# A change to a kernel

A Trainium2 kernel in raw Bass for eight cores. Each change is traced through the code before it is run; then its result is given, and at the end why.

## The inputs

From the reference program:

~~~python
kernel_name = 'mk_seq_preln_d1_jaxref_2048_43f538'
~~~

The reference program's inputs, by name, type and shape, before any split over the cores:

~~~text
L0_attn_x: float32 [4, 2048, 2048]
L0_attn_w_dq: float32 [2048, 768]
L0_attn_g_q: float32 [768]
L0_attn_w_uq: float32 [768, 3072]
L0_attn_w_dkv: float32 [2048, 512]
L0_attn_w_kr: float32 [2048, 64]
L0_attn_g_kv: float32 [512]
L0_attn_w_uk: float32 [512, 2048]
L0_attn_w_uv: float32 [512, 2048]
L0_attn_w_o: float32 [2048, 2048]
L0_ffn_wq_gate: int32 [5632, 2048]
L0_ffn_s_gate: float32 [5632]
L0_ffn_wq_up: int32 [5632, 2048]
L0_ffn_s_up: float32 [5632]
L0_ffn_wq_down: int32 [2048, 5632]
L0_ffn_s_down: float32 [2048]
~~~

## The kernel

This version passes the check below. Parts that the changes do not touch are left out, as marked.

~~~python
import math
import numpy as np
import ml_dtypes
import concourse.bass as bass
import concourse.mybir as mybir
from concourse.bass_utils import run_bass_kernel_spmd
F32 = mybir.dt.float32
BF16 = mybir.dt.bfloat16
I32 = mybir.dt.int32
AF = mybir.ActivationFunctionType
ALU = mybir.AluOpType
AX = mybir.AxisListType
S = 2048
DM = 2048
H = 16
NOPE = 128
RD = 64
VD = 128
QL = 768
KVL = 512
HID = 5632
NQ = 1024
NT = 16
SCALE = float(1.0 / math.sqrt(192.0))
LN_EPS = 1e-5
RMS_EPS = 1e-6
# ... lines 27 to 40 stand in the diff
C_LO = float(np.float64(2 * np.pi) - np.float64(C_HI) - np.float64(np.float32(C_MID)))
INV2PI = float(1.0 / (2 * np.pi))
LOG1E4_32 = float(np.log(10000.0) / 32.0)
class Count:
# ... lines 45 to 48 left out
    def up(self, *key, by=1):
        self.n += by
        self.table[(self.name,) + key] = self.n
        return self.h, by
    def dma(self, *key):
        return self.up(*key, by=16)
    def also(self, *key):
        self.table[(self.name,) + key] = self.n
    def at(self, *key):
        return self.h, self.table.get((self.name,) + key, 1)
    def now(self):
        return self.h, self.n
class Alloc:
# ... lines 62 to 72 left out
    def sb(self, name, shape, dt, side=None):
        return self.put(name, self.nc.sbuf_tensor("%s__%d" % (name, self.k), shape, dt, side=side))
    def ps(self, name, shape, dt=F32):
        return self.put(name, self.nc.psum_tensor("%s__%d" % (name, self.k), shape, dt))
    def free(self, *names):
        for name in sorted(names, key=lambda n: -self.order[n]):
            self.guards.pop(name).__exit__(None, None, None)
            self.order.pop(name)
class Mem:
    pass
def dram(nc):
    d = Mem()
    def inp(name, shape, dt=F32):
        return nc.dram_tensor(name, shape, dt, kind="ExternalInput").ap()
# ... lines 87 to 98 left out
    d.w_o = inp("w_o", [H * VD, DM])
# ... lines 100 to 104 left out
    d.s_down_b = inp("s_down_b", [128, DM])
    d.y_out = nc.dram_tensor("y", [NQ, DM], F32, kind="ExternalOutput").ap()
    d.x1_scr = nc.dram_tensor("x1_scr", [NQ, DM], F32, kind="Internal").ap()
    return d
def memory(nc):
    al, m = Alloc(nc), Mem()
# ... lines 111 to 118 stand in the diff
    m.epsln = sb("epsln", [128, 1], F32)
    m.epsrms = sb("epsrms", [128, 1], F32)
    m.sgate_c = sb("sgate_c", [128, NH], F32)
    m.sup_c = sb("sup_c", [128, NH], F32)
    m.pos = sb("pos", [128, NT], F32)
    m.second = sb("second", [128, 1], F32)
    m.invf = sb("invf", [128, 32], F32)
    m.invfr = sb("invfr", [128, 32], F32)
    m.st = [sb("st%d" % i, [128, 32], F32) for i in range(3)]
    m.st2 = [sb("st2%d" % i, [128, 32], F32) for i in range(2)]
    m.rs = [sb("rs%d" % i, [128, 8], F32) for i in range(2)]
# ... lines 130 to 145 stand in the diff
    m.cqT = at("cqT", [128, 6, NQ], BF16, 84)
    m.cos = at("cos", [128, NT, 32], F32, 96)
    m.sin = at("sin", [128, NT, 32], F32, 98)
    m.wcq = at("wcq", [128, 16, QL], BF16, 100)
    m.wq = [at("wq%d" % i, [128, 6, 1024], BF16, 100 + 12 * i) for i in range(3)]
    m.wuv = at("wuv", [128, 4, H * VD], BF16, 124)
    m.h = [at("h%d" % i, [128, DM], BF16, 164 + 4 * i) for i in range(2)]
    m.hT = [at("hT%d" % i, [128, 16, 128], BF16, 172 + 4 * i) for i in range(2)]
    m.gkv = at("gkv", [128, KVL], F32, 198)
    m.wkvr = at("wkvr", [128, 16, KVL + RD], BF16, 180)
    m.qa = at("qa", [128, 32, 32], F32, 152)
    m.qb = at("qb", [128, 32, 32], F32, 156)
    m.qr = [at("qr%d" % i, [128, H, 2, 32], BF16, 160 + 2 * i) for i in range(2)]
    m.qrs = [at("qrs%d" % i, [128, H, RD], BF16, 164 + 2 * i) for i in range(2)]
# ... lines 160 to 172 stand in the diff
    m.h2 = [at("h2%d" % i, [128, DM], BF16, (80, 196)[i]) for i in range(2)]
    m.gate = [at("gate%d" % i, [128, NQ], BF16, 80 + 2 * i) for i in range(2)]
    m.h2T = at("h2T", [128, 16, NQ], BF16, 84)
    m.ring = [at("ring%d" % i, [128, 2048], BF16, 116 + 4 * i if i < 5 else 192) for i in range(RING)]
    m.act = [at("act%d" % i, [128, NQ], BF16, 2 * i if i < 32 else 136 + 2 * (i - 32)) for i in range(NH)]
    m.sdbc = at("sdbc", [128, DM], F32, 160)
# ... lines 179 to 181 left out
    m.ps_v = [ps("ps_v%d" % i, [128, 512]) for i in range(2)]
    m.ps_cq = ps("ps_cq", [128, 1024])
    m.ps_t = ps("ps_t", [128, 8, 128], BF16)
    al.free("ps_t", "ps_cq", "ps_v1", "ps_v0", "ps_kv", "ps_h")
    m.ps_nq = ps("ps_nq", [128, 1024])
    m.ps_q = [ps("ps_q%d" % i, [128, 512]) for i in range(2)]
    m.ps_qp = ps("ps_qp", [128, 32, 32])
    m.ps_qt = ps("ps_qt", [64, 16, 128], BF16)
    al.free("ps_qt", "ps_qp")
# ... lines 191 to 201 stand in the diff
    m.ps_gate, m.ps_up = [], []
    for i in range(2):
        m.ps_gate.append(ps("ps_gate%d" % i, [128, 1024]))
        m.ps_up.append(ps("ps_up%d" % i, [128, 1024]))
    al.free("ps_gate0", "ps_gate1", "ps_up0", "ps_up1")
    m.ps_y = [ps("ps_y%d" % i, [128, 512]) for i in range(8)]
# ... lines 208 to 224 left out
        self.wo_in = [c("wo_in%d" % i) for i in range(16)]
# ... lines 226 to 239 left out
def head_of(u):
    return u // UNITS
def slot_of(u):
    return 0 if u % UNITS < 8 else 1
def block_of(u):
    return u % UNITS if u % UNITS < 8 else u % UNITS - 8
def first_of(u):
    return u % UNITS in (0, 8)
def last_of(u):
    return u % UNITS in (7, UNITS - 1)
def pass_of(u):
    return 2 * head_of(u) + slot_of(u)
def is_masked(u):
    return slot_of(u) == 0 or block_of(u) >= 8
# ... lines 254 to 266 stand in the diff
        e.dma_start(out=m.x[x_slot(n)][:, :], in_=src[(n % 8) * 128:(n % 8 + 1) * 128, :]).then_inc(*s.x_in[x_slot(n)].dma(n))
    rows(0)
    e.dma_start(out=m.pos[:, :], in_=d.pos).then_inc(*s.pos_in.dma("positions"))
    rows(1)
    e.dma_start(out=m.gkv[:, :], in_=d.g_kv_b).then_inc(*s.gkv_in.dma("g kv"))
    for n in range(2, NT):
# ... lines 273 to 277 left out
        if n == 5:
            for out_t, in_t in ((m.second[:, :], d.second), (m.gq[:, :], d.g_q_b),
                                (m.sgate_c[:, :], d.s_gate_t), (m.sup_c[:, :], d.s_up_t)):
                e.dma_start(out=out_t, in_=in_t).then_inc(*s.small.dma("constants"))
    for h in range(H):
        e.wait_ge(*s.dve.at("bound", h))
        e.dma_start(out=m.qpe[64:65, h, :], in_=m.bnd[h:h + 1, :]).then_inc(*s.bound_in.dma(h))
    sync_second(e, d, m, s)
def gpsimd_program(e, d, m, s):
# ... lines 287 to 293 left out
    for i in range(4):
        e.dma_start(out=m.wkvr[:, 4 * i:4 * i + 4, :], in_=d.w_kvr[:, 4 * i:4 * i + 4, :]).then_inc(*s.wkvr_in[i].dma("kvr"))
    e.wait_ge(*s.pe.at("kv", 0))
    for i in range(4):
        e.dma_start(out=m.wcq[:, 4 * i:4 * i + 4, :], in_=d.w_cq[:, 4 * i:4 * i + 4, :]).then_inc(*s.wcq_in[i].dma("cq"))
    e.wait_ge(*s.pe.at("kv", 5))
    e.dma_start(out=m.wuv[:, :, :], in_=d.w_uv).then_inc(*s.wuv_in.dma("uv"))
    e.wait_ge(*s.pe.at("projected", NT - 1))
    e.dma_start(out=m.wq[0][:, :, :], in_=d.w_uq_pe).then_inc(*s.wq_in[0].dma("pe"))
# ... lines 303 to 308 stand in the diff
        b = t % 2
        e.wait_ge(*s.dve.at("q products", t))
        if t >= 2:
            e.wait_ge(*s.pe.at("q turned", t - 2))
            e.wait_ge(*s.act.at("q pe squares", t - 2))
        e.tensor_tensor(m.qr[b][:, :, 0, :], qa[:, :, 0, :], qb[:, :, 1, :], ALU.subtract).then_inc(*pool.up("q lower", t))
        e.tensor_tensor(m.qr[b][:, :, 1, :], qa[:, :, 1, :], qb[:, :, 0, :], ALU.add).then_inc(*pool.up("q rotated", t))
# ... lines 316 to 348 stand in the diff
    def turn(n):
        t.wait_ge(*s.act.at("h", n))
        if n == 0:
# ... lines 352 to 355 left out
        for c in range(16):
            i = t.transpose(m.ps_h[:, c, :], m.h[n % 2][:, c * 128:(c + 1) * 128], m.iden[:, :])
            if c in (7, 15):
                i.then_inc(*pe.up("turned", n, c // 8))
# ... lines 360 to 384 left out
    def turn_kv(n):
# ... lines 386 to 389 left out
        elif n:
            t.wait_ge(*s.act.at("kvT", n - 1))
# ... lines 392 to 400 left out
    def values(pair, part):
# ... lines 402 to 404 left out
        kc = 2 * pair + part
        for hg in range(4):
# ... lines 407 to 438 left out
    def rotated_part(n):
        if n:
            t.wait_ge(*s.dve.at("q products", n - 1))
        else:
            t.wait_ge(*s.wq_in[0].at("pe"))
            t.wait_ge(*s.dve.at("cqT", NT - 1))
# ... lines 445 to 449 left out
                             m.wq[0][:, c, half * 512:(half + 1) * 512], start=(c == 0), stop=(c == 5))
        i.then_inc(*pe.up("q pe", n))
    def turn_queries(n):
# ... lines 453 to 458 stand in the diff
        i.then_inc(*pe.up("q turned", n))
    def query_head(h):
        if h % 8 == 0:
            t.wait_ge(*s.wq_in[1 + h // 8].at("no", h // 8))
        for n in range(2):
            j = 2 * h + n
            if h < 8:
                if h:
                    t.wait_ge(*(s.act if n else s.dve).at("q", j - 2))
                elif n:
                    t.wait_ge(*s.dve.at("v", 62))
            elif h < 10:
                if h == 8:
                    t.wait_ge(*(s.act if n else s.dve).at("q", j - 2))
                else:
                    t.wait_ge(*s.dve.at("q products", 7))
            else:
                t.wait_ge(*(s.act if n else s.dve).at("q", j - 4))
            for c in range(6):
                i = t.matmul(m.ps_q[n if h < 8 else j % 4][:, :], m.wq[1 + h // 8][:, c, (h % 8) * 128:(h % 8 + 1) * 128],
                             m.cqT[:, c, n * 512:(n + 1) * 512], start=(c == 0), stop=(c == 5))
            i.then_inc(*pe.up("q", j))
# ... lines 481 to 498 stand in the diff
            t.wait_ge(*s.wuk_in[g % 2].at(g))
        for c in range(4):
            i = t.matmul(out, m.wuk[g % 2][:, c, (h % 4) * 128:(h % 4 + 1) * 128], m.kvT[:, c, n * 512:(n + 1) * 512],
# ... lines 502 to 534 stand in the diff
            if i % UNITS == 0:
# ... lines 536 to 543 stand in the diff
                     m.qpe[:, h, sl * 512 + a0:(sl + 1) * 512], start=False, stop=True).then_inc(*pe.up("scores", i))
# ... lines 545 to 577 stand in the diff
    v.memset(m.kpe[64:65, :], 1.0).then_inc(*dve.up("ones row"))
    after()
    v.memset(m.pick[:, 15:16], 1.0).then_inc(*dve.up("pick"))
    v.wait_ge(*s.pool.at("iota mask"))
    v.tensor_scalar(m.iden[:, :], m.idif[:, :], 0.0, None, ALU.is_equal).then_inc(*dve.up("identity"))
    v.wait_ge(*s.act.at("freq"))
    v.wait_ge(*s.pos_in.at("positions"))
    for n in range(NT):
        v.tensor_scalar(m.ta[:, n, :], m.invf[:, :], m.pos[:, n:n + 1], None, ALU.mult).then_inc(*dve.up("angle"))
    after()
    v.tensor_scalar(m.tk[:, :, :], m.ta[:, :, :], INV2PI, None, ALU.mult).then_inc(*dve.up("turns"))
# ... lines 589 to 592 left out
    for part in (C_HI, C_MID, C_LO):
        after()
        v.tensor_scalar(m.t1[:, :, :], m.tk[:, :, :], part, None, ALU.mult).then_inc(*dve.up("part"))
# ... lines 596 to 599 left out
    def stats(n):
# ... lines 601 to 609 left out
        v.reciprocal(st[:, 27:28], st[:, 26:27]).then_inc(*dve.up("rdev", n))
        after()
        v.tensor_scalar(st[:, 28:29], st[:, 24:25], st[:, 27:28], -1.0, ALU.mult, ALU.mult).then_inc(*dve.up("shift", n))
    def turned_left(n):
        v.wait_ge(*s.pe.at("turned", n, 0))
# ... lines 615 to 617 left out
    def kv_rows(n):
        rs = m.rs[n % 2]
        v.wait_ge(*s.act.at("kv dev", n))
        v.reciprocal(rs[:, 4:5], rs[:, 2:3]).then_inc(*dve.up("kv rdev", n))
        after()
        if n >= 2:
            v.wait_ge(*s.pe.at("kv turned", n - 2))
        v.scalar_tensor_tensor(m.kvn[n % 2][:, 0:KVL], kv_bank(m, n)[:, :], rs[:, 4:5], m.gkv[:, :],
                               ALU.mult, ALU.mult).then_inc(*dve.up("kv", n))
    def rotate_key(n):
        v.wait_ge(*(s.act.at("cq dev", n) if n >= 8 else s.pe.at("projected", n)))
        kr = m.ps_cq[:, QL:QL + RD].rearrange("p (two f) -> p two f", two=2)
        v.tensor_tensor(m.ra[:, 0:2, :], kr, m.cos[:, n, :].unsqueeze(1).to_broadcast([128, 2, 32]), ALU.mult).then_inc(*dve.up("k cos", n))
        v.tensor_tensor(m.ra[:, 2:4, :], kr, m.sin[:, n, :].unsqueeze(1).to_broadcast([128, 2, 32]), ALU.mult).then_inc(*dve.up("k sin", n))
        after()
        v.tensor_sub(m.kvn[n % 2][:, KVL:KVL + 32], m.ra[:, 0, :], m.ra[:, 3, :]).then_inc(*dve.up("k lower", n))
        v.tensor_add(m.kvn[n % 2][:, KVL + 32:KVL + 64], m.ra[:, 1, :], m.ra[:, 2, :]).then_inc(*dve.up("k rotated", n))
    def cq_rows(n):
        rs = m.rs[n % 2]
        v.reciprocal(rs[:, 5:6], rs[:, 3:4]).then_inc(*dve.up("cq rdev", n))
        after()
        if n >= 10:
            v.wait_ge(*s.pe.at("cq turned", n - 2))
        v.scalar_tensor_tensor(m.cqn[n % 2][:, :], m.ps_cq[:, 0:QL], rs[:, 5:6], m.gq[:, :],
                               ALU.mult, ALU.mult).then_inc(*dve.up("cq", n))
    def cq_columns(n):
        v.wait_ge(*s.pe.at("cq turned", n))
        v.tensor_copy(m.cqT[:, :, (n - 8) * 128:(n - 7) * 128], m.ps_t[:, 0:6, :]).then_inc(*dve.up("cqT", n))
# ... lines 646 to 652 stand in the diff
    v.wait_ge(*s.gkv_in.at("g kv"))
    v.wait_ge(*s.act.at("trig"))
    v.tensor_mul(m.tk[:, :, :], m.tk[:, :, :], m.t2[:, :, :]).then_inc(*dve.up("half sine"))
    after()
    v.tensor_scalar(m.tk[:, :, :], m.tk[:, :, :], 2.0, None, ALU.mult).then_inc(*dve.up("sine 2"))
    v.tensor_scalar(m.t2[:, :, :], m.t1[:, :, :], -2.0, 1.0, ALU.mult, ALU.add).then_inc(*dve.up("cosine 2"))
# ... lines 659 to 663 left out
    v.tensor_scalar(m.sin[:, :, :], m.t1[:, :, :], 2.0, None, ALU.mult).then_inc(*dve.up("sin"))
    v.tensor_scalar(m.cos[:, :, :], m.t2[:, :, :], -2.0, 1.0, ALU.mult, ALU.add).then_inc(*dve.up("cos"))
    for n in range(8):
# ... lines 667 to 672 left out
        if n == 7:
            v.wait_ge(*s.small.at("constants"))
            v.tensor_scalar(m.mask[64:128, :], m.mdif[64:128, :], 0.0, m.second[64:128, 0:1], ALU.mult, ALU.add).then_inc(*dve.up("mask"))
# ... lines 676 to 702 left out
    def query_sums(n):
        v.wait_ge(*s.act.at("q pe squares", n))
        v.reduce_sum(m.qsf[:, n % 2, :], m.qrs[n % 2][:, :, :], AX.X).then_inc(*dve.up("q pe sums of", n))
        after()
        v.tensor_copy(m.qs[:, n, :], m.qsf[:, n % 2, :]).then_inc(*dve.up("q pe sums", n))
# ... lines 708 to 713 stand in the diff
            v.wait_ge(*s.pool.at("q rotated", n - 1))
        v.tensor_tensor(m.qa[:, :, :], m.ps_qp[:, :, :], m.cos[:, 8 + n, :].unsqueeze(1).to_broadcast([128, 32, 32]),
                        ALU.mult).then_inc(*dve.up("q cos", n))
        v.tensor_tensor(m.qb[:, :, :], m.ps_qp[:, :, :], m.sin[:, 8 + n, :].unsqueeze(1).to_broadcast([128, 32, 32]),
                        ALU.mult).then_inc(*dve.up("q products", n))
# ... lines 719 to 730 stand in the diff
    def bound(h):
        k2, z, r, w = m.kmx[:, 16:17], m.kmx[:, 17:18], m.kmx[:, 18:19], m.kmx[:, 19:20]
# ... lines 733 to 738 stand in the diff
        after()
        v.scalar_tensor_tensor(w, k2, r, z, ALU.mult, ALU.add).then_inc(*dve.up("root", h))
# ... lines 741 to 776 stand in the diff
    copy(m.kvT[:, :, c0:c0 + 256].rearrange("p c (b k) -> p c b k", b=2)[:, :, :, off:off + 64],
         m.ps_t[:, 0:4, :].rearrange("p c (b k) -> p c b k", b=2)).then_inc(*count.up("kvT rows", n))
    copy(m.kpe[0:64, c0:c0 + 256].rearrange("p (b k) -> p b k", b=2)[:, :, off:off + 64],
         m.ps_t[0:64, 4, :].rearrange("p (b k) -> p b k", b=2)).then_inc(*count.up("kvT", n))
def scalar_program(a, d, m, s):
    act = s.act
    def after():
        a.wait_ge(*act.now())
# ... lines 785 to 788 left out
    def deviation(n):
        st = m.st[n % 3]
        a.wait_ge(*s.dve.at("var", n))
        a.activation(st[:, 26:27], st[:, 25:26], AF.Sqrt, bias=m.epsln[:, 0:1]).then_inc(*act.up("dev", n))
    def normalise(n):
        st = m.st[n % 3]
        a.wait_ge(*s.dve.at("shift", n))
        if n >= 2:
            a.wait_ge(*s.pe.at("turned", n - 2, 1))
        a.activation(m.h[n % 2][:, :], m.x[x_slot(n)][:, :], AF.Identity, bias=st[:, 28:29], scale=st[:, 27:28]).then_inc(*act.up("h", n))
    def turned_right(n):
        a.wait_ge(*s.pe.at("turned", n, 1))
        if n >= 2:
            a.wait_ge(*s.pe.at("projected", n - 2))
        a.activation(m.hT[n % 2][:, 8:16, :], m.ps_h[:, 8:16, :], AF.Copy).then_inc(*act.up("hT", n))
    def copy(out, in_):
        return a.activation(out, in_, AF.Copy)
    def kv_root(n):
        rs = m.rs[n % 2]
        a.wait_ge(*s.pe.at("kv", n))
        if n >= 2:
            a.wait_ge(*s.pe.at("kv turned", n - 2))
        a.activation(m.kvn[n % 2][:, 0:KVL], kv_bank(m, n)[:, :], AF.Square, accum_out=rs[:, 0:1]).then_inc(*act.up("kv squares", n))
        after()
        a.activation(rs[:, 2:3], rs[:, 0:1], AF.Sqrt, scale=1.0 / KVL, bias=m.epsrms[:, 0:1]).then_inc(*act.up("kv dev", n))
    def cq_root(n):
        rs = m.rs[n % 2]
        a.wait_ge(*s.pe.at("projected", n))
        if n >= 10:
            a.wait_ge(*s.pe.at("cq turned", n - 2))
        a.activation(m.cqn[n % 2][:, :], m.ps_cq[:, 0:QL], AF.Square, accum_out=rs[:, 1:2]).then_inc(*act.up("cq squares", n))
        after()
        a.activation(rs[:, 3:4], rs[:, 1:2], AF.Sqrt, scale=1.0 / QL, bias=m.epsrms[:, 0:1]).then_inc(*act.up("cq dev", n))
# ... lines 822 to 828 stand in the diff
    deviation(1)
    normalise(1)
    a.wait_ge(*s.dve.at("sine squared"))
    a.activation(m.t2[:, :, :], m.t1[:, :, :], AF.Sqrt, bias=1.0, scale=-1.0).then_inc(*act.up("trig"))
# ... lines 833 to 840 left out
    for n in range(8, NT):
# ... lines 842 to 851 left out
        if n + 2 < NT:
            normalise(n + 2)
        cq_root(n)
        if n >= 10:
            value_rows(j + 5)
# ... lines 857 to 862 stand in the diff
            a.wait_ge(*s.dve.at("q pe sums", n - 2))
        a.activation(m.qrs[n % 2][:, :, :], m.qr[n % 2][:, :, :, :].rearrange("p h two f -> p h (two f)"),
# ... lines 865 to 870 stand in the diff
        a.activation(m.q[:, h, 512:1024], m.ps_q[1 if h < 8 else (2 * h + 1) % 4][:, :], AF.Copy).then_inc(*act.up("q", 2 * h + 1))
        for n in (1, 0):
            if n:
                after()
            else:
                a.wait_ge(*s.dve.at("q", 2 * h))
            if h:
                a.wait_ge(*s.pe.at("q norms", h - 1, n))
            a.activation(m.qsq[n][:, :], m.q[:, h, n * 512:(n + 1) * 512], AF.Square).then_inc(*act.up("q squares", h, n))
    for n in range(8):
        if n:
            rotated_squares(n - 1)
        query_rows(n)
        if n:
            rotated_columns(n - 1)
# ... lines 886 to 903 stand in the diff
            a.wait_ge(*s.pe.at("scores", i))
            if i >= 4:
# ... lines 906 to 919 stand in the diff
            src = (d.wg if i % 2 == 0 else d.wu)[i // 2, :, :]
        else:
            src = d.wd[(i - 2 * NH) // 11, (i - 2 * NH) % 11, :, :]
        e.dma_start(out=m.stg[i % STG][:, :], in_=src).then_inc(*s.stg_in[i % STG].dma(i))
    for tt in range(8):
# ... lines 925 to 928 left out
        else:
            e.wait_ge(*s.pe.at("k", H - 1, 3))
        e.dma_start(out=m.x1t[b][:, :], in_=d.x_own[tt * 128:(tt + 1) * 128, :]).then_inc(*s.xr_in[b].dma("ln2", tt))
# ... lines 932 to 935 left out
def gpsimd_second(e, d, m, s):
    for tt in range(8):
        e.wait_ge(*s.dve.at("x1", tt, 3))
        e.dma_start(out=d.x1_scr[tt * 128:(tt + 1) * 128, :], in_=m.x1t[tt % 2][:, :]).then_inc(*s.x1_out[tt % 2].dma(tt))
    e.wait_ge(*s.pe.at("o", 7, 3))
    e.dma_start(out=m.sdbc[:, :], in_=d.s_down_b).then_inc(*s.s_down_in.dma("s_down"))
# ... lines 942 to 944 left out
    for ds in range(4):
        for tt in range(8):
            i = ds * 8 + tt
            b = i % 4
            if i >= 4:
                e.wait_ge(*s.dve.at("y", i - 4))
                e.dma_start(out=d.y_out[((i - 4) % 8) * 128:((i - 4) % 8 + 1) * 128, (i - 4) // 8 * 512:((i - 4) // 8 + 1) * 512],
                            in_=m.y1[b][:, :]).then_inc(*s.y_out[b].dma(i - 4))
            e.dma_start(out=m.x1r[b][:, :],
                        in_=d.x1_scr[tt * 128:(tt + 1) * 128, ds * 512:(ds + 1) * 512]).then_inc(*s.x1_in[b].dma(i))
    for i in range(28, 32):
        b = i % 4
        e.wait_ge(*s.dve.at("y", i))
        e.dma_start(out=d.y_out[(i % 8) * 128:(i % 8 + 1) * 128, 1536:2048], in_=m.y1[b][:, :]).then_inc(*s.y_out[b].dma(i))
# ... lines 959 to 965 stand in the diff
        t.wait_ge(*s.act.at("ln2 h", tt))
        if tt:
            t.wait_ge(*s.dve.at("h2T", tt - 1))
            t.wait_ge(*s.act.at("h2T", tt - 1))
        for c in range(16):
# ... lines 971 to 988 stand in the diff
        g = 2 * hc + which
        pp = (m.ps_up if which else m.ps_gate)[hc % 2]
# ... lines 991 to 1014 left out
    for ds in range(4):
# ... lines 1016 to 1025 left out
        for tt in range(8):
            if ds:
                t.wait_ge(*s.dve.at("y", (ds - 1) * 8 + tt))
# ... lines 1029 to 1045 left out
        for tt in range(8):
            part(9, 11, tt).then_inc(*pe.up("y", ds * 8 + tt))
        pe.also("used", g0 + 9)
        pe.also("used", g0 + 10)
def vector_second(v, d, m, s):
# ... lines 1051 to 1056 left out
    for tt in range(8):
        b = tt % 2
        st = m.st2[b]
        for ds in range(4):
            v.wait_ge(*s.pe.at("o", tt, ds))
            if ds == 0:
                v.wait_ge(*s.xr_in[b].at("ln2", tt))
            xp = m.x1t[b][:, ds * 512:(ds + 1) * 512]
# ... lines 1065 to 1070 stand in the diff
            h2t_left(v, m, s, tt - 1)
        if tt < AHEAD:
            cast(tt)
        v.wait_ge(*s.act.at("ln2 dev", tt))
        v.reciprocal(st[:, 27:28], st[:, 26:27]).then_inc(*dve.up("ln2 rdev", tt))
        v.wait_ge(*dve.now())
        v.tensor_scalar(st[:, 28:29], st[:, 24:25], st[:, 27:28], -1.0, ALU.mult, ALU.mult).then_inc(*dve.up("ln2 shift", tt))
    h2t_left(v, m, s, 7)
    for hc in range(NH):
# ... lines 1080 to 1083 left out
        v.scalar_tensor_tensor(m.act[hc][:, :], m.ps_up[hc % 2][:, :], m.sup_c[:, hc:hc + 1], m.gate[hc % 2][:, :],
                               ALU.mult, ALU.mult).then_inc(*dve.up("act", hc))
    v.wait_ge(*s.s_down_in.at("s_down"))
    for ds in range(4):
# ... lines 1088 to 1091 left out
        for tt in range(8):
# ... lines 1093 to 1097 left out
            v.tensor_mul(m.y1[b][:, :], m.ps_y[tt][:, :], m.sdbc[:, ds * 512:(ds + 1) * 512]).then_inc(*dve.up("scaled", i))
# ... lines 1099 to 1101 left out
def h2t_left(v, m, s, tt):
    v.wait_ge(*s.pe.at("h2 turned", tt, 0))
    v.tensor_copy(m.h2T[:, 0:8, tt * 128:(tt + 1) * 128], m.ps_t2[:, 0:8, :]).then_inc(*s.dve.up("h2T", tt))
def scalar_second(a, d, m, s):
    act = s.act
    def h2t_right(tt):
        a.wait_ge(*s.pe.at("h2 turned", tt, 1))
        a.activation(m.h2T[:, 8:16, tt * 128:(tt + 1) * 128], m.ps_t2[:, 8:16, :], AF.Copy).then_inc(*act.up("h2T", tt))
    for tt in range(8):
# ... lines 1111 to 1113 left out
        a.activation(st[:, 26:27], st[:, 25:26], AF.Sqrt, bias=m.epsln[:, 0:1]).then_inc(*act.up("ln2 dev", tt))
# ... lines 1115 to 1150 left out
def kernel(**inputs):
# ... lines 1152 to 1180 left out
    for core in range(8):
# ... lines 1182 to 1192 left out
    for core in range(8):
        b, rows = sels[core]
        y[b][rows] = np.asarray(res.results[core]["y"], dtype=np.float32)
    return y
~~~

## The check

Each version is built for the chip and then run in the instruction-level simulator with its race detector on. The run must end, and the outputs must be finite and agree with the reference within bounds. A version can fail by a data race, a semaphore race, a deadlock, NaN or inf, wrong values, a read of memory that it has not written, or a refusal by the build. The simulator fills memory that was never written with NaN and refuses most reads of bytes that still belong to an earlier tile.

## Change 1, to the kernel above

~~~diff
--- before.py
+++ after.py
@@ -27,14 +27,15 @@
 MAGIC = 8388608.0
 NH = HID // 128
 TOP = 229344
-BASE = TOP - 200 * 1024
+BASE = TOP - 201 * 1024
 STG = 3
 RING = 6
 AHEAD = 4
 UNITS = 24
 NU = H * UNITS
-KRING = 4
-LOOK = 3
+KRING = 3
+LOOK = 2
+VP = VD + 2
 ROOT_BITS = float(0x1FBD1DF5)
 C_HI = 6.28125
 C_MID = float(np.float32(2 * np.pi - C_HI))
@@ -111,8 +112,8 @@
     m.al = al
     sb, ps = al.sb, al.ps
     def at(name, shape, dt, kb):
-        return nc.alloc_sbuf_tensor_at(name, shape, dt, offset=BASE + int(kb * 1024))
-    m.ones_mat = sb("ones_mat", [128, 128], BF16)
+        return nc.alloc_sbuf_tensor_at(name, shape, dt, offset=BASE + int((kb if kb < 64 else kb + 1) * 1024))
+    m.ones_16 = sb("ones_16", [64, 16], BF16)
     m.iden = sb("iden", [128, 128], BF16)
     m.pick = sb("pick", [128, 143], BF16)
     m.mask = sb("mask", [128, 64], BF16)
@@ -130,16 +131,17 @@
     m.qs = sb("qs", [128, 8, 16], BF16)
     m.qsf = sb("qsf", [128, 2, 16], F32)
     m.kmx = sb("kmx", [16, 32], F32)
-    m.ra = sb("ra", [128, 4, 32], F32)
+    m.rec = [sb("rec%d" % i, [128, 2], F32) for i in range(2)]
     m.bnd = sb("bnd", [16, NQ], BF16)
-    m.kvn = [sb("kvn%d" % i, [128, KVL + RD], BF16) for i in range(2)]
+    m.kvn = [sb("kvn0", [128, KVL + RD], BF16), at("kvn1", [128, KVL + RD], BF16, 162.5)]
+    m.ra = at("ra", [128, 4, 32], F32, 162)
     m.x = [at("x%d" % i, [128, DM], F32, 8 * i if i < 4 else 140 + 8 * (i - 4)) for i in range(6)]
     m.ta, m.tk, m.t1, m.t2 = [at("trig%d" % i, [128, NT, 32], F32, 32 + 2 * i) for i in range(4)]
     m.cqn = [at("cqn%d" % i, [128, QL], BF16, 156 + 1.5 * i) for i in range(2)]
     m.gq = at("gq", [128, QL], F32, 159)
     m.idif = at("idif", [128, 128], F32, 46)
     m.mdif = at("mdif", [128, 64], F32, 46.5)
-    m.v = at("v", [128, H, 16, VD], BF16, 0)
+    m.v = at("v", [128, H, 16, VP], BF16, 0)
     m.wo_sb = at("wo_sb", [128, 16, DM], BF16, 0)
     m.kvT = at("kvT", [128, 4, S], BF16, 64)
     m.kpe = at("kpe", [65, S], BF16, 80)
@@ -160,13 +162,14 @@
     m.qsq = [at("qsq%d" % i, [128, 512], BF16, 96 + 2 * i) for i in range(2)]
     m.q = at("q", [128, H, NQ], BF16, 136)
     m.qpe = at("qpe", [65, H, NQ], BF16, 168)
-    m.kno = [at("kno%d" % i, [128, S], BF16, 84 + 4 * i) for i in range(KRING)]
-    m.p = [at("p%d" % i, [128, 512], BF16, 108 + i) for i in range(4)]
-    m.rec = [at("rec%d" % i, [128, 512], F32, 112 + 2 * i) for i in range(2)]
-    m.ksq = at("ksq", [128, S], BF16, 116)
-    m.kpe_sq = at("kpe_sq", [64, S], BF16, 120)
+    m.kno = [at("kno%d" % i, [128, S], BF16, (108, 112, 132)[i]) for i in range(KRING)]
+    m.p = [at("p%d" % i, [128, 512], BF16, 84 + i) for i in range(4)]
+    m.cn = [at("cn%d" % i, [128, 2, 128], BF16, 92 + 0.5 * i) for i in range(2)]
+    m.ksq = at("ksq", [128, S], BF16, 120)
+    m.kpe_sq = at("kpe_sq", [64, S], BF16, 196)
     m.wuk = [at("wuk%d" % i, [128, 4, 512], BF16, 100 + 4 * i) for i in range(2)]
-    m.qn = at("qn", [16, NQ], F32, 132)
+    m.qn = [at("qn%d" % i, [16, NQ], F32, (116, 88)[i]) for i in range(2)]
+    m.wo_last = at("wo_last", [128, DM], BF16, 192)
     m.x1t = [at("x1t%d" % i, [128, DM], F32, 64 + 8 * i) for i in range(2)]
     m.x1r = [at("x1r%d" % i, [128, 512], F32, 64 + 2 * i) for i in range(4)]
     m.y1 = [at("y1%d" % i, [128, 512], F32, 72 + 2 * i) for i in range(4)]
@@ -191,11 +194,11 @@
     m.ps_q += [ps("ps_q%d" % i, [128, 512]) for i in (2, 3)]
     m.ps_k = [ps("ps_k%d" % i, [128, 512]) for i in range(2)]
     al.free("ps_k1", "ps_k0", "ps_q3", "ps_q2", "ps_q1", "ps_q0", "ps_nq")
+    m.ps_x = [None, [ps("ps_x1%d" % i, [128, 512]) for i in range(2)]]
     m.ps_s = [ps("ps_s%d" % i, [128, 512]) for i in range(3)]
-    m.ps_cx = [ps("ps_cx%d" % i, [128, 512]) for i in range(2)]
-    m.ps_sm = [ps("ps_sm%d" % i, [128, 512]) for i in range(2)]
+    m.ps_x[0] = [ps("ps_x0%d" % i, [128, 512]) for i in range(2)]
     m.ps_f = ps("ps_f", [128, 512])
-    al.free("ps_f", "ps_sm1", "ps_sm0", "ps_cx1", "ps_cx0", "ps_s2", "ps_s1", "ps_s0")
+    al.free("ps_f", "ps_x01", "ps_x00", "ps_s2", "ps_s1", "ps_s0", "ps_x11", "ps_x10")
     m.ps_o = [ps("ps_o%d" % i, [128, 512]) for i in range(6)]
     m.ps_t2 = ps("ps_t2", [128, 16, 128], BF16)
     al.free("ps_t2", *["ps_o%d" % i for i in range(6)])
@@ -254,13 +257,24 @@
 def start_of(u):
     return 64 * (block_of(u) % 8) if is_masked(u) else 0
 def key_step(u):
+    h, r = head_of(u), u % UNITS
+    return (h + LOOK, {5: 0, 7: 1, 21: 2, 23: 3}[r]) if h < H - LOOK and r in (5, 7, 21, 23) else None
+def norm_step(u):
+    h, r = head_of(u), u % UNITS
+    if r in (9, 11) and h < H - LOOK:
+        return h + LOOK, (r - 9) // 2
+    return (h - 1 + LOOK, 2 + r // 2) if r in (1, 3) and 1 <= h <= H - LOOK else None
+def ctx_done(u):
     r = u % UNITS
-    return r // 2 if head_of(u) < H - LOOK and r in (1, 3, 5, 7) else None
-def norm_step(u):
-    r = u % UNITS
-    return (r - 10) // 2 if head_of(u) < H - LOOK and r in (10, 12, 14, 16) else None
-def key_count(s, h, n):
-    return s.act if n % 2 or h >= LOOK else s.dve
+    return 4 * head_of(u) + (3, 7, 19, 23).index(r) if r in (3, 7, 19, 23) else None
+def ctx_turn(u):
+    return ctx_done(u - 2) if u >= 2 else None
+def ctx_bank(m, k):
+    return m.ps_x[k // 2 % 2][k % 2]
+def ctx_rows(m, k):
+    return ctx_bank(m, k)[:, 0:2 * (VD + 1)].rearrange("p (c f) -> p c f", c=2)
+def ctx_columns(m, k):
+    return ctx_bank(m, k)[:, 260:388].bitcast(BF16)
 def sync_program(e, d, m, s):
     def rows(n):
         src = d.x_oth if n < 8 else d.x_own
@@ -303,6 +317,7 @@
     e.dma_start(out=m.wq[1][:, :, :], in_=d.w_uq_no[0, :, :, :]).then_inc(*s.wq_in[1].dma("no", 0))
     e.wait_ge(*s.pe.at("v", 63))
     e.dma_start(out=m.wq[2][:, :, :], in_=d.w_uq_no[1, :, :, :]).then_inc(*s.wq_in[2].dma("no", 1))
+    e.memset(m.v[:, :, :, VD:VP], 1.0).then_inc(*pool.up("ones column"))
     qa = m.qa[:, :, :].rearrange("p (h two) f -> p h two f", two=2)
     qb = m.qb[:, :, :].rearrange("p (h two) f -> p h two f", two=2)
     for t in range(8):
@@ -316,33 +331,27 @@
     e.wait_ge(*s.pe.at("q pe", 7))
     for g in range(2):
         e.dma_start(out=m.wuk[g][:, :, :], in_=d.w_uk[g, :, :, :]).then_inc(*s.wuk_in[g].dma(g))
-    def key_squares(h, n):
-        e.wait_ge(*key_count(s, h, n).at("k", h, n))
-        if h:
-            e.wait_ge(*s.pe.at("k norms", h - 1, n))
-        sl = slice(n * 512, (n + 1) * 512)
-        e.tensor_tensor(m.ksq[:, sl], m.kno[h % KRING][:, sl], m.kno[h % KRING][:, sl], ALU.mult).then_inc(*pool.up("k squares", h, n))
-    for h in range(LOOK):
-        for n in range(4):
-            key_squares(h, n)
-    for i in range(NU + 2):
-        if i < NU and is_masked(i):
+    for i in range(NU):
+        if is_masked(i):
             a0 = start_of(i)
+            if a0 % 128:
+                if i >= 4:
+                    e.wait_ge(*s.pe.at("values", i - 4))
+                e.memset(m.p[i % 4][:, a0 - 64:a0], 0.0).then_inc(*pool.up("left of the diagonal", i))
             e.wait_ge(*s.act.at("exp", i))
             e.tensor_tensor(m.p[i % 4][:, a0:a0 + 64], m.p[i % 4][:, a0:a0 + 64], m.mask[:, :], ALU.mult).then_inc(*pool.up("masked", i))
-        if i >= 4 and key_step(i - 4) is not None:
-            key_squares(head_of(i - 4) + LOOK, key_step(i - 4))
-        if i >= 2 and (i - 2) % UNITS == 20:
-            h = head_of(i - 2)
+        h = head_of(i)
+        if i % UNITS == 10:
             if h:
                 e.wait_ge(*s.pe.at("values", h * UNITS - 1))
                 e.dma_start(out=m.wo_sb[:, h - 1, :], in_=d.w_o[(h - 1) * 128:h * 128, :]).then_inc(*s.wo_in[h - 1].dma("o"))
-            if h in (3 - LOOK, 7 - LOOK):
-                g = 2 if h == 3 - LOOK else 3
+            if h == H - 1:
+                e.wait_ge(*s.pe.at("scores", 14 * UNITS - 1))
+                e.dma_start(out=m.wo_last[:, :], in_=d.w_o[h * 128:(h + 1) * 128, :]).then_inc(*s.wo_in[h].dma("o"))
+            if h in (4 - LOOK, 8 - LOOK):
+                g = 2 if h == 4 - LOOK else 3
                 e.wait_ge(*s.pe.at("k", 4 * g - 5, 3))
                 e.dma_start(out=m.wuk[g % 2][:, :, :], in_=d.w_uk[g, :, :, :]).then_inc(*s.wuk_in[g % 2].dma(g))
-    e.wait_ge(*s.pe.at("values", NU - 1))
-    e.dma_start(out=m.wo_sb[:, H - 1, :], in_=d.w_o[(H - 1) * 128:H * 128, :]).then_inc(*s.wo_in[H - 1].dma("o"))
     gpsimd_second(e, d, m, s)
 def tensor_program(t, d, m, s):
     pe = s.pe
@@ -453,6 +462,8 @@
         t.wait_ge(*s.pool.at("q rotated", n))
         if n:
             t.wait_ge(*s.act.at("q pe", n - 1))
+        else:
+            t.wait_ge(*s.dve.at("k pe max", 1))
         rows = m.qr[n % 2][:, :, :, :].rearrange("p h two f -> p h (two f)")
         for h in range(H):
             i = t.transpose(m.ps_qt[:, h, :], rows[:, h, :], m.iden[:, :])
@@ -481,18 +492,31 @@
     def query_norms(h):
         for n in range(2):
             t.wait_ge(*s.act.at("q squares", h, n))
+            if h == 0:
+                t.wait_ge(*s.dve.at("k pe max", 0))
+            elif h == 8:
+                t.wait_ge(*s.act.at("q length", 0))
             t.matmul(m.ps_nq[:, n * 512:(n + 1) * 512], m.pick[:, 15 - h:143 - h], m.qsq[n][:, :],
-                     start=(h == 0), stop=(h == H - 1)).then_inc(*pe.up("q norms", h, n))
+                     start=(h % 8 == 0), stop=(h % 8 == 7)).then_inc(*pe.up("q norms", h, n))
+    def rotated_norms():
+        t.wait_ge(*s.dve.at("q pe sums", 7))
+        for n in range(8):
+            t.matmul(m.ps_nq[0:16, n * 128:(n + 1) * 128], m.qs[:, n, :], m.iden[:, :], start=False, stop=False)
+    def rotated_key_norms():
+        t.wait_ge(*s.act.at("k pe squares"))
+        after = m.ps_qt[0:16, :, :].rearrange("p h f -> p (h f)").bitcast(F32)
+        for n in range(4):
+            out = (m.ps_nq[0:16, :] if n < 2 else after)[:, n % 2 * 512:(n % 2 + 1) * 512]
+            t.matmul(out, m.ones_16[:, :], m.kpe_sq[:, n * 512:(n + 1) * 512], start=True, stop=True).then_inc(*pe.up("k pe norms", n))
     for n in range(8):
         rotated_part(n)
+        if n == 0:
+            rotated_key_norms()
         query_head(n)
         if n:
             query_norms(n - 1)
             turn_queries(n - 1)
     turn_queries(7)
-    for h in range(8, H):
-        query_head(h)
-        query_norms(h - 1)
     def project_keys(h, n, out):
         g = h // 4
         if h % 4 == 0 and n == 0:
@@ -502,33 +526,33 @@
                          start=(c == 0), stop=(c == 3))
         i.then_inc(*pe.up("k", h, n))
     def key_norms(h, n, out):
-        t.wait_ge(*s.pool.at("k squares", h, n))
-        t.wait_ge(*s.act.at("k pe squares"))
-        sl = slice(n * 512, (n + 1) * 512)
-        t.matmul(out, m.pick[:, 15 - h:143 - h], m.ksq[:, sl], start=True, stop=False)
-        t.matmul(out, m.pick[0:64, 15 - h:143 - h], m.kpe_sq[:, sl], start=False, stop=True).then_inc(*pe.up("k norms", h, n))
-    def first_keys(h):
-        for n in range(4):
-            j = 4 * h + n
-            if j == 0:
-                t.wait_ge(*s.act.at("q pe", 7))
-            if j >= 2:
-                t.wait_ge(*key_count(s, (j - 2) // 4, j % 2).at("k", (j - 2) // 4, (j - 2) % 4))
-            project_keys(h, n, m.ps_k[j % 2][:, :])
-    def first_norms(h):
-        for n in range(4):
-            if h:
-                t.wait_ge(*s.dve.at("k max", h - 1, n))
-            key_norms(h, n, m.ps_q[n][:, :])
-    first_keys(0)
-    t.wait_ge(*s.dve.at("q pe sums", 7))
-    for n in range(8):
-        t.matmul(m.ps_nq[0:16, n * 128:(n + 1) * 128], m.qs[:, n, :], m.iden[:, :], start=False, stop=False)
+        t.wait_ge(*s.dve.at("k squares", h, n))
+        t.matmul(out, m.pick[:, 15 - h:143 - h], m.ksq[:, n * 512:(n + 1) * 512], start=True, stop=True).then_inc(*pe.up("k norms", h, n))
+    def first_norms(j):
+        if j:
+            t.wait_ge(*s.dve.at("k max", (j - 1) // 4, (j - 1) % 4))
+        key_norms(j // 4, j % 4, m.ps_k[1][:, :])
+    for h in range(8, H):
+        j = h - 8
+        query_head(h)
+        if h == 8:
+            rotated_norms()
+        query_norms(h - 1)
+        if j:
+            t.wait_ge(*s.act.at("k", (j - 1) // 4, (j - 1) % 4))
+        else:
+            t.wait_ge(*s.act.at("q pe", 7))
+        project_keys(j // 4, j % 4, m.ps_k[0][:, :])
+        if j:
+            first_norms(j - 1)
+    rotated_norms()
     query_norms(H - 1)
-    for h in range(1, LOOK):
-        first_keys(h)
-        first_norms(h - 1)
-    first_norms(LOOK - 1)
+    first_norms(7)
+    def turn_context(k):
+        t.wait_ge(*s.dve.at("ctx rows", k))
+        for c in range(2):
+            i = t.transpose(ctx_columns(m, k)[:, c * 128:(c + 1) * 128], m.cn[k % 2][:, c, :], m.iden[:, :])
+        i.then_inc(*pe.up("ctx turned", k))
     for i in range(NU + 2):
         if i < NU:
             h, sl, kc, a0 = head_of(i), slot_of(i), block_of(i), start_of(i)
@@ -536,8 +560,10 @@
                 t.wait_ge(*s.bound_in.at(h))
             if i >= 3:
                 t.wait_ge(*s.act.at("exp", i - 3))
-            elif i == 2:
-                t.wait_ge(*s.dve.at("k max", LOOK - 1, 3))
+            elif i < 2:
+                t.wait_ge(*(s.act if i else s.dve).at("q", 28 + i))
+            else:
+                t.wait_ge(*s.dve.at("q", 30))
             t.matmul(m.ps_s[i % 3][:, a0:512], m.kno[h % KRING][:, kc * 128:(kc + 1) * 128],
                      m.q[:, h, sl * 512 + a0:(sl + 1) * 512], start=True, stop=False)
             t.matmul(m.ps_s[i % 3][:, a0:512], m.kpe[:, kc * 128:(kc + 1) * 128],
@@ -545,33 +571,39 @@
         if i < 2:
             continue
         u = i - 2
-        h, kc, a0, b = head_of(u), block_of(u), start_of(u), pass_of(u) % 2
-        hk, n = h + LOOK, key_step(u)
-        if n is not None:
-            if n:
+        h, kc, p = head_of(u), block_of(u), pass_of(u)
+        if key_step(u) is not None:
+            hk, n = key_step(u)
+            if n % 2:
                 t.wait_ge(*s.act.at("k", hk, n - 1))
-            elif h:
+            elif n:
+                t.wait_ge(*s.dve.at("k max", hk, 1))
+            else:
                 t.wait_ge(*s.dve.at("k max", hk - 1, 3))
             project_keys(hk, n, m.ps_f[:, :])
-        n = norm_step(u)
-        if n is not None:
-            if n:
-                t.wait_ge(*s.dve.at("k max", hk, n - 1))
-            else:
-                t.wait_ge(*s.act.at("k", hk, 3))
+        if norm_step(u) is not None:
+            hk, n = norm_step(u)
+            t.wait_ge(*(s.dve.at("k max", hk, n - 1) if n % 2 else s.act.at("k", hk, n + 1)))
             key_norms(hk, n, m.ps_f[:, :])
-        t.wait_ge(*(s.pool.at("masked", u) if is_masked(u) else s.act.at("exp", u)))
-        if first_of(u) and pass_of(u) >= 2:
-            t.wait_ge(*s.dve.at("ctx", pass_of(u) - 2))
-        t.matmul(m.ps_cx[b][:, a0:512], m.v[:, h, kc, :], m.p[u % 4][:, a0:512], start=first_of(u), stop=last_of(u))
-        t.matmul(m.ps_sm[b][:, a0:512], m.ones_mat[:, :], m.p[u % 4][:, a0:512], start=first_of(u),
-                 stop=last_of(u)).then_inc(*pe.up("values", u))
+        if ctx_turn(u) is not None:
+            turn_context(ctx_turn(u))
+        first = start_of(u) // 128
+        for c in range(3, first - 1, -1):
+            if c == 3:
+                t.wait_ge(*s.act.at("exp", u))
+            if c == first and is_masked(u):
+                t.wait_ge(*s.pool.at("masked", u))
+            if kc == 0 and c % 2 and p >= 2:
+                t.wait_ge(*s.dve.at("ctx", 2 * (p - 2) + c // 2))
+            i2 = t.matmul(ctx_rows(m, 2 * p + c // 2)[:, c % 2, :], m.p[u % 4][:, c * 128:(c + 1) * 128], m.v[:, h, kc, 0:VD + 1],
+                          start=(kc == 0 and c % 2 == 1), stop=(c % 2 == 1 and kc == 8 * slot_of(u) + 2 * c + 1))
+        i2.then_inc(*pe.up("values", u))
     tensor_second(t, d, m, s)
 def vector_program(v, d, m, s):
     dve = s.dve
     def after():
         v.wait_ge(*dve.now())
-    v.memset(m.ones_mat[:, :], 1.0).then_inc(*dve.up("ones"))
+    v.memset(m.ones_16[:, :], 1.0).then_inc(*dve.up("ones"))
     v.memset(m.pick[:, :], 0.0).then_inc(*dve.up("zeros"))
     v.memset(m.epsln[:, :], LN_EPS).then_inc(*dve.up("eps"))
     v.memset(m.epsrms[:, :], RMS_EPS).then_inc(*dve.up("eps"))
@@ -646,7 +678,7 @@
     def value_rows(n):
         kc, hg = n // 4, n % 4
         v.wait_ge(*s.pe.at("v", n))
-        v.tensor_copy(m.v[:, hg * 4:(hg + 1) * 4, kc, :], m.ps_v[0][:, :].rearrange("p (h f) -> p h f", h=4)).then_inc(*dve.up("v", n))
+        v.tensor_copy(m.v[:, hg * 4:(hg + 1) * 4, kc, 0:VD], m.ps_v[0][:, :].rearrange("p (h f) -> p h f", h=4)).then_inc(*dve.up("v", n))
     stats(0)
     turned_left(0)
     stats(1)
@@ -708,6 +740,13 @@
     def query_rows(h):
         v.wait_ge(*s.pe.at("q", 2 * h))
         v.tensor_copy(m.q[:, h, 0:512], m.ps_q[0 if h < 8 else (2 * h) % 4][:, :]).then_inc(*dve.up("q", 2 * h))
+    def rotated_key_max():
+        for i in range(2):
+            ps = m.ps_qt[0:16, :, :].rearrange("p h f -> p (h f)").bitcast(F32) if i else m.ps_nq[0:16, :]
+            v.wait_ge(*s.pe.at("k pe norms", 2 * i + 1))
+            v.reduce_max(m.kmx[:, 20 + i:21 + i], ps, AX.X).then_inc(*dve.up("k pe max", i))
+        after()
+        v.reduce_max(m.kmx[:, 22:23], m.kmx[:, 20:22], AX.X).then_inc(*dve.up("k pe max of all"))
     for n in range(8):
         v.wait_ge(*s.pe.at("q pe", n))
         if n:
@@ -719,12 +758,15 @@
         query_rows(n)
         if n:
             query_sums(n - 1)
+        else:
+            rotated_key_max()
     query_sums(7)
-    for h in range(8, H):
-        query_rows(h)
-    def key_rows(h, n, ps):
-        v.wait_ge(*s.pe.at("k", h, n))
-        v.tensor_copy(m.kno[h % KRING][:, n * 512:(n + 1) * 512], ps).then_inc(*dve.up("k", h, n))
+    def key_squares(h, n):
+        sl = slice(n * 512, (n + 1) * 512)
+        v.wait_ge(*s.act.at("k", h, n))
+        if h:
+            v.wait_ge(*s.pe.at("k norms", h - 1, n))
+        v.tensor_tensor(m.ksq[:, sl], m.kno[h % KRING][:, sl], m.kno[h % KRING][:, sl], ALU.mult).then_inc(*dve.up("k squares", h, n))
     def key_max(h, n, ps):
         v.wait_ge(*s.pe.at("k norms", h, n))
         v.reduce_max(m.kmx[:, n:n + 1], ps, AX.X).then_inc(*dve.up("k max", h, n))
@@ -733,6 +775,8 @@
         after()
         v.reduce_max(k2, m.kmx[:, 0:4], AX.X).then_inc(*dve.up("k max of", h))
         after()
+        v.tensor_add(k2, k2, m.kmx[:, 22:23]).then_inc(*dve.up("k max of both", h))
+        after()
         v.tensor_scalar(z.bitcast(I32), k2.bitcast(I32), 0.5, ROOT_BITS, ALU.mult, ALU.add).then_inc(*dve.up("root guess", h))
         after()
         v.reciprocal(r, z).then_inc(*dve.up("over guess", h))
@@ -741,36 +785,44 @@
         after()
         if h:
             v.wait_ge(*s.bound_in.at(h - 1))
-        else:
-            v.wait_ge(*s.act.at("q length"))
-        v.tensor_scalar(m.bnd[:, :], m.qn[:, :], w, -0.51, ALU.mult, ALU.mult).then_inc(*dve.up("bound", h))
-    def first_bound(h):
-        for n in range(4):
-            key_max(h, n, m.ps_q[n][0:16, :])
-        bound(h)
-    for h in range(LOOK):
-        for n in (0, 2):
-            key_rows(h, n, m.ps_k[0][:, :])
-        if h:
-            first_bound(h - 1)
-    first_bound(LOOK - 1)
-    def normalise(p):
-        h, sl, b = p // 2, p % 2, p % 2
-        v.wait_ge(*s.pe.at("values", h * UNITS + (UNITS - 1 if sl else 7)))
-        v.reciprocal(m.rec[b][:, :], m.ps_sm[b][:, :]).then_inc(*dve.up("one over sum", p))
-        after()
-        v.scalar_tensor_tensor(m.q[:, h, sl * 512:(sl + 1) * 512], m.ps_cx[b][:, :], 1.0, m.rec[b][:, :],
-                               ALU.mult, ALU.mult).then_inc(*dve.up("ctx", p))
+        if h in (0, 8):
+            v.wait_ge(*s.act.at("q length", h // 8))
+        v.tensor_scalar(m.bnd[:, :], m.qn[h // 8][:, :], w, -0.51, ALU.mult, ALU.mult).then_inc(*dve.up("bound", h))
+    for h in range(8, H):
+        j = h - 8
+        query_rows(h)
+        if j:
+            key_max((j - 1) // 4, (j - 1) % 4, m.ps_k[1][0:16, :])
+        if j == 4:
+            bound(0)
+        key_squares(j // 4, j % 4)
+    key_max(1, 3, m.ps_k[1][0:16, :])
+    bound(1)
+    def normalise(k):
+        v.reciprocal(m.rec[k % 2][:, :], ctx_rows(m, k)[:, :, VD]).then_inc(*dve.up("one over sum", k))
+        after()
+        if k >= 2:
+            v.wait_ge(*s.pe.at("ctx turned", k - 2))
+        v.tensor_tensor(m.cn[k % 2][:, :, :], ctx_rows(m, k)[:, :, 0:VD],
+                        m.rec[k % 2][:, :].unsqueeze(2).to_broadcast([128, 2, VD]), ALU.mult).then_inc(*dve.up("ctx rows", k))
     for u in range(NU):
-        h = head_of(u)
-        if last_of(u):
-            normalise(pass_of(u))
-        n = norm_step(u)
-        if n is not None:
-            key_max(h + LOOK, n, m.ps_f[0:16, :])
+        if u and key_step(u - 1) is not None:
+            key_squares(*key_step(u - 1))
+        if ctx_turn(u) is not None:
+            context_columns(v, m, s, ctx_turn(u))
+        if ctx_done(u) is not None:
+            v.wait_ge(*s.pe.at("values", u))
+            normalise(ctx_done(u))
+        if norm_step(u) is not None:
+            h, n = norm_step(u)
+            key_max(h, n, m.ps_f[0:16, :])
             if n == 3:
-                bound(h + LOOK)
+                bound(h)
     vector_second(v, d, m, s)
+def context_columns(v, m, s, k):
+    v.wait_ge(*s.pe.at("ctx turned", k))
+    q0 = k % 4 * 256
+    v.tensor_copy(m.q[:, k // 4, q0:q0 + 256], ctx_columns(m, k)).then_inc(*s.dve.up("ctx", k))
 def kv_columns(copy, e, m, s, count, n):
     off, c0 = (64, n * 256) if n < 8 else (0, (n - 8) * 256)
     e.wait_ge(*s.pe.at("kv turned", n))
@@ -822,7 +874,7 @@
     def value_rows(n):
         kc, hg = n // 4, n % 4
         a.wait_ge(*s.pe.at("v", n))
-        a.activation(m.v[:, hg * 4:(hg + 1) * 4, kc, :], m.ps_v[1][:, :].rearrange("p (h f) -> p h f", h=4), AF.Copy).then_inc(*act.up("v", n))
+        a.activation(m.v[:, hg * 4:(hg + 1) * 4, kc, 0:VD], m.ps_v[1][:, :].rearrange("p (h f) -> p h f", h=4), AF.Copy).then_inc(*act.up("v", n))
     deviation(0)
     normalise(0)
     turned_right(0)
@@ -857,6 +909,8 @@
             value_rows(j + 7)
     for j in range(49, 64, 2):
         value_rows(j)
+    a.wait_ge(*s.dve.at("kvT", NT - 1))
+    a.activation(m.kpe_sq[:, :], m.kpe[0:64, :], AF.Square).then_inc(*act.up("k pe squares"))
     def rotated_squares(n):
         a.wait_ge(*s.pool.at("q rotated", n))
         if n >= 2:
@@ -865,6 +919,8 @@
                      AF.Square).then_inc(*act.up("q pe squares", n))
     def rotated_columns(n):
         a.wait_ge(*s.pe.at("q turned", n))
+        if n == 0:
+            a.wait_ge(*s.pe.at("k pe norms", 3))
         a.activation(m.qpe[0:64, :, n * 128:(n + 1) * 128], m.ps_qt[:, :, :], AF.Copy).then_inc(*act.up("q pe", n))
     def query_rows(h):
         a.wait_ge(*s.pe.at("q", 2 * h + 1))
@@ -886,18 +942,18 @@
     rotated_squares(7)
     rotated_columns(7)
     a.wait_ge(*s.dve.at("q pe sums", 7))
-    for h in range(8, H):
-        query_rows(h)
+    def query_lengths(g):
+        a.wait_ge(*s.pe.at("q norms", 8 * g + 7, 1))
+        a.activation(m.qn[g][:, :], m.ps_nq[0:16, :], AF.Sqrt).then_inc(*act.up("q length", g))
     def key_rows(h, n, ps):
         a.wait_ge(*s.pe.at("k", h, n))
         a.activation(m.kno[h % KRING][:, n * 512:(n + 1) * 512], ps, AF.Copy).then_inc(*act.up("k", h, n))
-    for h in range(LOOK):
-        for n in (1, 3):
-            key_rows(h, n, m.ps_k[1][:, :])
-        if h == 0:
-            a.activation(m.kpe_sq[:, :], m.kpe[0:64, :], AF.Square).then_inc(*act.up("k pe squares"))
-            a.wait_ge(*s.pe.at("q norms", H - 1, 1))
-            a.activation(m.qn[:, :], m.ps_nq[0:16, :], AF.Sqrt).then_inc(*act.up("q length"))
+    for h in range(8, H):
+        query_rows(h)
+        if h == 8:
+            query_lengths(0)
+        key_rows((h - 8) // 4, (h - 8) % 4, m.ps_k[0][:, :])
+    query_lengths(1)
     for i in range(NU + 2):
         if i < NU:
             a0 = start_of(i)
@@ -906,14 +962,14 @@
                 a.wait_ge(*s.pe.at("values", i - 4))
             a.activation(m.p[i % 4][:, a0:512], m.ps_s[i % 3][:, a0:512], AF.Exp, scale=SCALE).then_inc(*act.up("exp", i))
         if i >= 2 and key_step(i - 2) is not None:
-            key_rows(head_of(i - 2) + LOOK, key_step(i - 2), m.ps_f[:, :])
+            key_rows(*key_step(i - 2), m.ps_f[:, :])
     scalar_second(a, d, m, s)
 def ring_free(s, i):
     return s.pe.at("used", i - RING)
 def sync_second(e, d, m, s):
     def weights(i):
         if i == 0:
-            e.wait_ge(*s.pe.at("values", NU - 1))
+            e.wait_ge(*s.pe.at("scores", 12 * UNITS - 1))
         if i >= STG:
             e.wait_ge(*s.dve.at("cast", i - STG))
         if i < 2 * NH:
@@ -959,7 +1015,7 @@
     for i in range(28, 32):
         e.wait_ge(*s.y_out[i % 4].at(i))
 def o_bank(tt, ds):
-    return (tt * 4 + ds + 4) % 6
+    return (tt * 4 + ds + 2) % 6
 def tensor_second(t, d, m, s):
     pe = s.pe
     def turn(tt):
@@ -971,18 +1027,28 @@
             i = t.transpose(m.ps_t2[:, c, :], m.h2[tt % 2][:, c * 128:(c + 1) * 128], m.iden[:, :])
             if c in (7, 15):
                 i.then_inc(*pe.up("h2 turned", tt, c // 8))
-    t.wait_ge(*s.dve.at("ctx", 2 * H - 1))
+    def turn_context(k):
+        t.wait_ge(*s.dve.at("ctx rows", k))
+        for c in range(2):
+            i = t.transpose(ctx_columns(m, k)[:, c * 128:(c + 1) * 128], m.cn[k % 2][:, c, :], m.iden[:, :])
+        i.then_inc(*pe.up("ctx turned", k))
+    t.wait_ge(*s.dve.at("ctx", 4 * H - 3))
     for tt in range(8):
         for ds in range(4):
             n = tt * 4 + ds
             if n >= 6:
                 t.wait_ge(*s.dve.at("x1", (n - 6) // 4, (n - 6) % 4))
+            elif n >= 4:
+                t.wait_ge(*s.dve.at("ctx", 4 * H - 6 + n))
             for c in range(16):
                 if n == 0:
                     t.wait_ge(*s.wo_in[c].at("o"))
                 i = t.matmul(m.ps_o[o_bank(tt, ds)][:, :], m.q[:, c:c + 1, tt * 128:(tt + 1) * 128],
-                             m.wo_sb[:, c:c + 1, ds * 512:(ds + 1) * 512], start=(c == 0), stop=(c == 15))
+                             m.wo_sb[:, c:c + 1, ds * 512:(ds + 1) * 512] if c < H - 1 else m.wo_last[:, ds * 512:(ds + 1) * 512],
+                             start=(c == 0), stop=(c == 15))
             i.then_inc(*pe.up("o", tt, ds))
+            if n == 0:
+                turn_context(4 * H - 1)
         if tt:
             turn(tt - 1)
     def gate_up(hc, which, nt):
@@ -1065,6 +1131,8 @@
             v.tensor_add(xp, m.ps_o[o_bank(tt, ds)][:, :], xp).then_inc(*dve.up("x1", tt, ds))
             v.wait_ge(*dve.now())
             v.bn_stats(st[:, ds * 6:(ds + 1) * 6], xp).then_inc(*dve.up("x1 stats", tt, ds))
+            if tt == 0 and ds == 0:
+                context_columns(v, m, s, 4 * H - 1)
         v.wait_ge(*dve.now())
         v.bn_aggr(st[:, 24:26], st[:, 0:24]).then_inc(*dve.up("ln2 var", tt))
         if tt:
~~~

### Trace

1. Hunks in order.
- Constants: `BASE` 1 KiB lower, `KRING=3`, `LOOK=2`, `VP=130`.
- `at()` shifts every offset of 64 or more by 1 KiB. `ones_mat` becomes `ones_16`; `kvn1` and `ra` move to 162.5 and 162; `rec` shrinks to [128,2].
- `v` widens to 130 columns. `kno`, `p`, `cn`, `kpe_sq`, `qn`, `wo_last` get new places.
- PSUM: `ps_x` (2x2 banks) replaces `ps_cx`/`ps_sm`.
- Schedules `key_step`, `norm_step`, `ctx_done`, `ctx_turn` are new.
- Pool writes the ones column and zeroes left of the diagonal; key squares leave it.
- PE: rotated key norms, two query-norm groups, keys 0 and 1 inside the h=8..15 loop, context as [query, 129], then transposes.
- DVE and ACT counterparts; the weight loads in `sync_second` start sooner; `o_bank` shifts; the last turn sits in the second half.

2. Space. `sb` tiles lose 256+512+1152 bytes and gain 32+16, a net 1872 saved against `BASE` dropping 1024. `v` is 16·16·130·2 = 66560 bytes = 65 KiB, ending where shifted `kvT` starts. `kpe_sq` ends at 200+1 = 201 KiB = `TOP`. It fits.

3. Overlays in the first half. `ra` and `kvn1` (162 to 163.625) lie past `gq` (159 to 162) and under `qr1`. `qr1` is written after "q products" 1, on DVE behind its `ra` reads, and after PE's "q pe", behind the `kvn1` transposes. `kpe_sq` (196 to 200) lies over `wkvr`, `gkv` and `qpe` heads 14 and 15. ACT writes it after `s.dve.at("kvT", NT - 1)`; the left-out lines presumably put that count on DVE. `rotated_columns(0)` overwrites it only after "k pe norms" 3.

4. Is the ones column seen by PE at u=0, c=3, which waits only for exp 0? `turn_queries(7)` earlier waited for Pool "q rotated" 7, a later count on the same semaphore than "ones column". Ordered. The memset itself follows `s.pe.at("v", 63)`, so the x and trig users are finished.

5. Does Pool's memset of `p1` at i=1, with no "values" wait, run over `cqT` still read by `query_head(15)`? At i=0 a0 is 0, so Pool first waits for exp 0, which follows scores 0 on PE. Matmuls complete in program order by the Trainium skill's TensorE page, so the heads are done. From i=5 the "values" i-4 wait covers reuse. `c == first` waits for "masked", counted after the zeroing.

6. PSUM handover. nq held banks 0,1, q0..q3 held 2..5, k held 6,7. Now x1 is 0,1, s is 2..4, x0 is 5,6, f is 7. Scores 0, 1, 2 wait for q 28 (DVE), 29 (ACT), 30 (DVE): the last readers of banks 2, 3, 4. x0's banks were read by ACT (q 31, `ps_k[0]`), before exp 0. x1's by `query_lengths(1)`, also before exp 0. f starts at u=5 after "k max" (1,3).

7. Norm groups. `query_norms(0)` starts after "k pe max" 0. `rotated_norms` adds before `query_norms(7)`, which stops; h=8 restarts after "q length" 0. The second copy runs before `query_norms(15)`. `qn0` serves bounds 0..7, `qn1` 8..15. `ps_qt` as fp32 gives [16,1024], and `turn_queries(0)` waits for "k pe max" 1.

8. Loop h=8..15, any cycle? PE at h=9: `query_head(9)`, norms 8 (ACT squares 8, "q length" 0), project k(0,1) after ACT k(0,0), then norms of k(0,0) after DVE squares 0 from its previous trip. DVE at h=9 copies q 18, then waits for those norms. ACT's squares 9 need norms 8, PE's q 19 and DVE's copy of q 18. At h=12 DVE has maxima 0..3 and runs `bound(0)`. No cycle. `kno0` and `kno1` lie over finished `wq0`/`wq1`; `kno2` (132) lies over `wq2` and is first written after u=5.

9. Accumulation. At kc=0 the order is c=3 (start), 2, 1 (start), 0. By the Trainium skill's PSUM page a start clears the bank's bits, so the even column block then overwrites, and later kc values add. Stops: c=1 at kc 3 or 11, c=3 at 7 or 15, matching r = 3, 19 and 7, 23. After kc=3 in slot 0, or kc=11 in slot 1, the next start is 256, so c is at least 2 and the bank being read is untouched.

10. Transposes use floats 260..387 of the same bank after "ctx rows"; the two data blocks end at 258. They clear bits only once the rows are read. Bank reuse at p≥2 waits for "ctx" of p-2. Overwriting `q` columns 0:256 of a slot is safe: scores kc≥4 in slot 0 and kc≥12 in slot 1 read from 256 on.

11. Steady keys: k0 at r=5, k1 at 7, norms 9 and 11, k2 at 21, k3 at 23, norms at 1 and 3 of the next head. At r=9 PE needs squares 0 (DVE u=6) and ACT k1 (i=9, behind scores 9, already issued). At r=11 it needs squares 1 (DVE u=8) and max 0 (u=9). DVE u=9 waits for the turn PE issues at u=9, whose rows came at DVE u=7. No circle. For h=14 the pair (15,2),(15,3) closes and `bound(15)` arrives 21 units early. `kno[(h+2)%3]` belonged to head h-1, whose scores are past.

12. `wo_sb` for head h-1 covers 4096(h-1)..4096h, while v of head h starts at 4160h. `wo_last` (192) overlays `qpe` heads 12 and 13, loaded after scores 335. `wuk` group 2 waits at i=58 for k(3,3), issued near i=49.

13. Tail. Head 15's last turn goes after o(0,0). o banks run 2,3,4,5,0,1: n=4 waits for ctx 62 (bank 0), n=5 for ctx 63 (bank 1). DVE makes ctx 63 after x1(0,0), needing only o(0,0). tt 0..1 read ctx 4h, at most 60, and "ctx" 61 was waited for. `stg` at 168..192 would suit the earlier "scores" 287 wait, but its line is left out. `ring5` over `wo_last` is cast after the x1 adds, as far as printed lines show.

14. Weighing: no printed line leaves an access unordered or a cycle. The riskiest access is the start-shared bank with the transposes at float 260, closed by the "ctx" wait at kc=0 and c odd. What remains is the unseen `stg` address and builder checks. The forecast is a pass.

Verdict before the run: it passes the check (chance of passing: 77 in 100).

### Result

The version passed the check. It also gave the right result on a Trainium2 chip.

## Why change 1 passed

A near version failed with a data race:

~~~text
PsumBankConflict: PSUM bank conflict (core 0): PE WRITE(ps_qt__36) and the earlier DVE READ(ps_qt__36) both use PSUM bank 6, partitions 0-31, and nothing orders them: the earlier instruction is DVE instruction #343 and engine PE is only synchronized with DVE instructions through #342.
Prior Instruction I-12286 : DVE TensorReduce out=[dt.float32@kmx__21_set+21:[[32, 16], [1, 1]]] in=[dt.float32@ps_qt__36_set:[[1024, 16], [1, 1024]]] op=AluOpType.max axis=AxisListType.X  update:S[dve_done]++1
[cut]
~~~

From that version to this one (the hunks that bear on the fault; 2 others are left out):

~~~diff
--- before.py
+++ after.py
@@ -169,5 +169,5 @@
     m.kpe_sq = at("kpe_sq", [64, S], BF16, 196)
     m.wuk = [at("wuk%d" % i, [128, 4, 512], BF16, 100 + 4 * i) for i in range(2)]
-    m.qn = [at("qn%d" % i, [16, NQ], F32, (132, 88)[i]) for i in range(2)]
+    m.qn = [at("qn%d" % i, [16, NQ], F32, (116, 88)[i]) for i in range(2)]
     m.wo_last = at("wo_last", [128, DM], BF16, 192)
     m.x1t = [at("x1t%d" % i, [128, DM], F32, 64 + 8 * i) for i in range(2)]
@@ -463,4 +463,6 @@
         if n:
             t.wait_ge(*s.act.at("q pe", n - 1))
+        else:
+            t.wait_ge(*s.dve.at("k pe max", 1))
         rows = m.qr[n % 2][:, :, :, :].rearrange("p h two f -> p h (two f)")
         for h in range(H):
~~~

The tightest spot is `ps_qt`, which this change borrows for half of the rotated key norms. `rotated_key_max` reads it on DVE through the `m.ps_qt[0:16, :, :]` view, and `turn_queries(0)` then has PE transpose into the same banks.

The new `else` branch, `t.wait_ge(*s.dve.at("k pe max", 1))`, orders them. The other waits PE has on DVE by then reach less far. "q products" 0 and "q" 0 are counted before the maxima, and `query_norms(0)` waits only for "k pe max" 0.

The near version lacked that branch. Its message shows the gap. The earlier access is DVE #343, a max from `ps_qt__36` into `kmx` at offset 21, the `i=1` reduction. PE was synchronized only through #342, likely the `i=0` reduction. PE's write in bank 6 is likely the first transpose of `turn_queries(0)`.

The deciding rule comes from the message, and the PSUM page agrees: two engines must not use one bank and quadrant unordered.

The near version also kept `qn0` at 132, inside `wq2` (124 to 136), which heads 9 to 15 have still to read when `query_lengths(0)` writes it. Here it is at 116, in the finished `wq1`. That second hazard was not run to a message.

The trace in hindsight. The forecast was right. Step 7 decided it: "`turn_queries(0)` waits for "k pe max" 1" is the line whose absence failed the near version, though the trace ranked the context banks as riskier. The counts recompute: 1872 bytes net saved, 65 KiB for `v`, stops at r 3, 7, 19 and 23, `bound(15)` 21 units early.

Step 3 rested on a guess that the last "kvT" count is DVE's. Step 13 rested on the unprinted `stg` address and on unseen cast lines. The pass settles these doubts for this version, and the builder-check doubt of step 14. Step 8 closed `kno0` and `kno1` but did not place `qn0` or `ksq`; 116 to 120 and 120 to 124 both lie in the finished `wq1`.

To carry over. When a change lends a PSUM tile to an extra reader on another engine, find the tile's next writer, and any next reader on another engine, and check that what each has waited for covers the last of the new reads; a wait for the first of two reductions does not cover the second.
